# A change to a kernel

A Trainium2 kernel in raw Bass for eight cores. Each change is traced through the code before it is run; then its result is given, and at the end why.

## The inputs

From the reference program:

~~~python
kernel_name = 'mk_seq_preln_d1_jaxref_1024_e77b6c'
~~~

The reference program's inputs, by name, type and shape, before any split over the cores:

~~~text
L0_attn_x: float32 [8, 4096, 1024]
L0_attn_norm_weight: float32 [1024]
L0_attn_w_qkv: float32 [384, 1024]
L0_attn_temperature: float32 [8, 1, 1]
L0_attn_w_out: float32 [1024, 128]
L0_ffn_W_Q: float32 [1024, 1024]
L0_ffn_W_K: float32 [1024, 1024]
L0_ffn_W_O: float32 [1024, 1024]
L0_ffn_W_inv: float32 [1024, 1024]
L0_ffn_V_fwd: float32 [8, 1024, 64]
L0_ffn_W_fwd: float32 [8, 1024, 64]
L0_ffn_U_fwd: float32 [8, 1024, 64]
L0_ffn_b_fwd: float32 [8, 1024]
L0_ffn_V_inv: float32 [8, 1024, 64]
L0_ffn_W_inv_exp: float32 [8, 1024, 64]
L0_ffn_U_inv: float32 [8, 1024, 64]
L0_ffn_b_inv: float32 [8, 1024]
L0_ffn_router_w1: float32 [1024, 1024]
L0_ffn_router_b1: float32 [1024]
L0_ffn_router_w2: float32 [8, 1024]
L0_ffn_router_b2: float32 [8]
L0_ffn_alpha_bi: float32 []
L0_ffn_expert_bias: float32 [8]
~~~

## The kernel

This version passes the check below.

~~~python
import numpy as np
import concourse.bass as bass
import concourse.mybir as mybir
from concourse.bass_utils import run_bass_kernel_spmd
F32 = mybir.dt.float32
BF16 = mybir.dt.bfloat16
AF = mybir.ActivationFunctionType
ALU = mybir.AluOpType
AX = mybir.AxisListType
D = 1024
T = 4096
NCH = 8
HEADS = 8
KEXP = 8
KR = 512
TILE = 512
NT = T // TILE
EPS_LN = 1e-5
EPS_RMS = 1e-6
def _pack_cm(m):
    r, c = m.shape
    return np.ascontiguousarray(
        m.reshape(r // 128, 128, c).transpose(1, 0, 2).reshape(128, -1))
def _tiles(xb):
    return np.ascontiguousarray(
        xb.reshape(NT, TILE, NCH, 128).transpose(0, 3, 2, 1).reshape(NT * 128, NCH * TILE))
def _host_prep(inp):
    g = {k: np.asarray(v, dtype=np.float32) for k, v in inp.items()}
    w = {}
    xs = [_tiles(g["L0_attn_x"][b]) for b in range(8)]
    w["wqkvT"] = _pack_cm(np.ascontiguousarray(g["L0_attn_w_qkv"].T))
    w["woutT"] = _pack_cm(np.ascontiguousarray(g["L0_attn_w_out"].T))
    w["WQ"] = _pack_cm(g["L0_ffn_W_Q"])
    w["WK"] = _pack_cm(g["L0_ffn_W_K"])
    w["WIN"] = _pack_cm(g["L0_ffn_W_inv"])
    w["WINT"] = _pack_cm(np.ascontiguousarray(g["L0_ffn_W_inv"].T))
    w["R1T"] = _pack_cm(np.ascontiguousarray(g["L0_ffn_router_w1"].T))
    w["WOT"] = _pack_cm(np.ascontiguousarray(g["L0_ffn_W_O"].T))
    for name, key in (("Vf", "V_fwd"), ("Wf", "W_fwd"), ("Vix", "W_inv_exp"), ("Wiy", "V_inv")):
        w[name] = _pack_cm(g["L0_ffn_" + key].transpose(1, 0, 2).reshape(D, KR))
    u = np.concatenate([g["L0_ffn_U_fwd"].transpose(1, 0, 2).reshape(D, KR),
                        g["L0_ffn_U_inv"].transpose(1, 0, 2).reshape(D, KR)], axis=1)
    w["U"] = _pack_cm(u)
    w["bT"] = _pack_cm(np.concatenate([g["L0_ffn_b_fwd"].T, g["L0_ffn_b_inv"].T], axis=1))
    r2t = _pack_cm(np.ascontiguousarray(g["L0_ffn_router_w2"].T)).reshape(128, NCH, KEXP)
    r2 = np.zeros((128, 2, NCH, 128), dtype=np.float32)
    r2[:, 0, :, 0:8] = r2t
    r2[:, 1, :, 8:16] = r2t
    w["R2"] = r2.reshape(128, -1)
    w["gamma"] = np.ascontiguousarray(g["L0_attn_norm_weight"].reshape(NCH, 128).T)
    w["r1b"] = np.ascontiguousarray(g["L0_ffn_router_b1"].reshape(NCH, 128).T)
    w["temp"] = np.ascontiguousarray(np.repeat(g["L0_attn_temperature"].reshape(8), 16).reshape(128, 1))
    w["r2b"] = np.ascontiguousarray(np.tile(g["L0_ffn_router_b2"].reshape(8), 2).reshape(16, 1))
    w["eb"] = np.ascontiguousarray(np.tile(g["L0_ffn_expert_bias"].reshape(8), 2).reshape(16, 1))
    alpha = g["L0_ffn_alpha_bi"].reshape(1)
    w["alpha"] = np.ascontiguousarray(np.repeat(alpha, 128).reshape(128, 1))
    w["alpha16"] = np.concatenate([np.ones(8, np.float32), np.repeat(alpha, 8)]).reshape(16, 1)
    w["ident"] = np.eye(128, dtype=np.float32)
    mask = np.full((128, 128), -30000.0, dtype=np.float32)
    for h in range(HEADS):
        mask[16 * h:16 * h + 16, 16 * h:16 * h + 16] = 0.0
    w["mask"] = mask
    nv = np.zeros((128, NT, 4, 2), dtype=np.float32)
    for blk in range(32):
        nv[:, blk // 4, blk % 4, :] = (1.0 / (blk * 128 + np.arange(128) + 1.0))[:, None]
    w["nvinv"] = nv.reshape(128, -1)
    esel = np.zeros((128, NCH, 128), dtype=np.float32)
    for kc in range(NCH):
        for p in range(128):
            esel[2 * kc + p // 64, kc, p] = 1.0
    w["Esel"] = esel.reshape(128, -1)
    return xs, w
FOLD = {"UO": 0, "hF": 16, "vF": 32, "M": 40, "hI": 56, "vI": 72, "C": 80, "BF": 88, "BI": 96, "end": 104}
def rch(ap_, c, w=TILE):
    return ap_[:, c * w:(c + 1) * w]
def vslot(s, what, k):
    first = 8 if s + 1 < NT else 0
    base = 40 * s
    if what == "proj":
        return base + k
    if what == "out":
        return base + first + 24 + k
    pair = first + (2 * k if k < 4 else 8 + 4 * (k - 4))
    if what == "yw":
        return base + pair
    if what == "xv":
        return base + pair + 1
    return base + first + 8 + 4 * (k // 2) + 2 + k % 2
def build_program():
    nc = bass.Bass("TRN2", target_bir_lowering=False)
    dx = nc.dram_tensor("xT", [NT * 128, NCH * TILE], F32, kind="ExternalInput").ap()
    dout = nc.dram_tensor("outT", [NT * 128, NCH * TILE], F32, kind="ExternalOutput").ap()
    dw = {}
    for name, shape in [
        ("wqkvT", [128, NCH * 384]), ("woutT", [128, 1024]),
        ("WQ", [128, NCH * D]), ("WK", [128, NCH * D]), ("WIN", [128, NCH * D]),
        ("WINT", [128, NCH * D]), ("R1T", [128, NCH * D]), ("WOT", [128, NCH * D]),
        ("U", [128, NCH * D]), ("bT", [128, NCH * 16]), ("R2", [128, 2 * NCH * 128]),
        ("Vf", [128, NCH * KR]), ("Wf", [128, NCH * KR]),
        ("Vix", [128, NCH * KR]), ("Wiy", [128, NCH * KR]),
        ("gamma", [128, 8]), ("r1b", [128, 8]), ("temp", [128, 1]),
        ("r2b", [16, 1]), ("eb", [16, 1]), ("alpha", [128, 1]), ("alpha16", [16, 1]),
        ("ident", [128, 128]), ("mask", [128, 128]), ("nvinv", [128, NT * 8]),
        ("Esel", [128, NCH * 128]),
    ]:
        dw[name] = nc.dram_tensor(name, shape, F32, kind="ExternalInput").ap()
    def sb(name, shape, dtype):
        return nc.alloc_sbuf_tensor(name, shape, dtype).ap()
    AhF = sb("AhF", [128, NCH * D], BF16)
    AhI = sb("AhI", [128, NCH * D], BF16)
    AvF = sb("AvF", [128, NCH * KR], BF16)
    AvI = sb("AvI", [128, NCH * KR], BF16)
    R1Tb = nc.alloc_sbuf_tensor("R1Tb", [128, NCH * D], BF16)
    Bfi = R1Tb.ap()
    R1Tb = R1Tb.ap()
    BF, BI = Bfi[:, 0:NCH * KR], Bfi[:, NCH * KR:2 * NCH * KR]
    UO = sb("UO", [128, NCH * D], BF16)
    vfm = sb("vfm", [128, T], BF16)
    WATb = sb("WATb", [128, D], BF16)
    R2b = sb("R2b", [128, 2 * NCH * 128], BF16)
    Eselb = sb("Eselb", [128, NCH * 128], BF16)
    bO = sb("bO", [128, D], BF16)
    wfm = sb("wfm", [128, TILE], BF16)
    m2b = sb("m2b", [128, TILE], F32)
    varb = sb("varb", [128, TILE], F32)
    ssb = [sb("ssb0", [128, TILE], F32), sb("ssb1", [128, TILE], F32)]
    bTb = sb("bTb", [128, NCH * 16], BF16)
    identb = sb("identb", [128, 128], BF16)
    identf = sb("identf", [128, 128], F32)
    nvinvS = sb("nvinvS", [128, NT * 8], F32)
    negid = sb("negid", [128, 128], BF16)
    invd = sb("invd", [128, 128], BF16)
    ones1F = sb("ones1F", [1, 128], F32)
    rkrow = sb("rkrow", [1, 128], F32)
    onesCol = sb("onesCol", [128, 1], F32)
    epsA = sb("epsA", [128, 1], F32)
    epsB = sb("epsB", [128, 1], F32)
    gammaS = sb("gammaS", [128, 8], F32)
    r1bS = sb("r1bS", [128, 8], F32)
    tempS = sb("tempS", [128, 1], F32)
    ethS = sb("ethS", [128, 1], F32)
    r2bS = sb("r2bS", [16, 1], F32)
    ebS = sb("ebS", [16, 1], F32)
    bias2 = sb("bias2", [16, 1], F32)
    alphaS = sb("alphaS", [128, 1], F32)
    alpha16 = sb("alpha16S", [16, 1], F32)
    nqk = sb("nqk", [128, 2 * NT], F32)
    sqn = sb("sqn", [128, 2], F32)
    rqk = sb("rqk", [128, 2], F32)
    sclq = sb("sclq", [128, 1], F32)
    smx1 = sb("smx1", [128, 1], F32)
    smx2 = sb("smx2", [128, 1], F32)
    carry = sb("carry", [128, NCH], F32)
    smxM = sb("smxM", [128, 8], F32)
    sumM = sb("sumM", [128, 8], F32)
    smxQ = sb("smxQ", [128, 8], F32)
    wts = sb("wts", [128, 64], BF16)
    SBUF_TOP = 229344
    base = (nc._sbuf_addr_for_side("left") + 31) // 32 * 32
    KB = 1024
    def at(name, shape, dtype, off):
        size = int(np.prod(shape[1:])) * mybir.dt.size(dtype)
        assert base + off + size <= SBUF_TOP, (name, base + off + size - SBUF_TOP)
        return nc.alloc_sbuf_tensor_at(name, shape, dtype, offset=base + off).ap()
    Ub = at("Ub", [128, NCH * D], BF16, 0)
    WINTb = at("WINTb", [128, NCH * D], BF16, 0)
    WINb = at("WINb", [128, NCH * D], BF16, 0)
    WOTb = at("WOTb", [128, NCH * D], BF16, 16 * KB)
    Vfb = at("Vfb", [128, NCH * KR], BF16, 16 * KB)
    Wiyb = at("Wiyb", [128, NCH * KR], BF16, 16 * KB)
    Vixb = at("Vixb", [128, NCH * KR], BF16, 24 * KB)
    Wfb = at("Wfb", [128, NCH * KR], BF16, 24 * KB)
    WQb = at("WQb", [128, NCH * D], BF16, 32 * KB)
    WKb = at("WKb", [128, NCH * D], BF16, 32 * KB)
    Mb = at("Mb", [128, NCH * D], BF16, 48 * KB)
    Cb = at("Cb", [128, NCH * KR], BF16, 48 * KB)
    x16 = [at(f"x16_{i}", [128, NCH * TILE], BF16, (48 + 8 * i) * KB) for i in range(4)]
    xsq = at("xsq", [128, NCH * TILE], BF16, 80 * KB)
    wqc = at("wqc", [128, NCH * 384], BF16, 88 * KB)
    wqf = at("wqf", [128, NCH * 384], F32, 36 * KB)
    qk = [at(f"qk{i}", [128, 2 * TILE], BF16, (32 + 2 * i) * KB) for i in range(2)]
    trs = [at(f"trs{i}", [128, 1024], BF16, (36 + 2 * i) * KB) for i in range(2)]
    nsqj = at("nsqj", [128, TILE], BF16, 40 * KB)
    woutb = at("woutb", [128, D], BF16, 48 * KB)
    maskS = at("maskS", [128, 128], F32, 50 * KB)
    simsb = at("simsb", [128, 128], F32, 51 * KB)
    colsb = at("colsb", [128, 128], F32, 52 * KB)
    Ab = at("Ab", [128, 128], BF16, 53 * KB)
    ybuf = [at("ybuf0", [128, NCH * TILE], F32, 64 * KB),
            at("ybuf1", [128, NCH * TILE], F32, 0),
            at("ybuf2", [128, NCH * TILE], F32, 16 * KB)]
    cumS = at("cumS", [128, NCH * TILE], F32, 32 * KB)
    P2 = at("P2", [128, NCH * TILE], BF16, 48 * KB)
    yn = [at("yn0", [128, NCH * TILE], BF16, 88 * KB), at("yn1", [128, NCH * TILE], BF16, 56 * KB)]
    ysq0 = at("ysq0", [128, NCH * TILE], BF16, 80 * KB)
    hsb = [at(f"hsb{i}", [128, TILE], BF16, (80 + i) * KB) for i in range(3)]
    lgsb = at("lgsb", [16, TILE], BF16, 83 * KB)
    bank = [nc.alloc_psum_tensor(f"pb{i}", [128, 512], F32).ap() for i in range(8)]
    bank16 = [x.bitcast(BF16) for x in bank]
    names = (
        "ld_wqkv", "ld_gamma", "ld_temp", "ld_mask", "ld_identf", "ld_r1b", "ld_r2b", "ld_eb",
        "ld_alpha", "ld_alpha16", "ld_nvinv", "ld_identb", "ld_wout", "ld_R2", "ld_Esel", "ld_bT",
        "ld_U", "ld_WOT", "ld_WQ", "ld_R1T", "ld_WINT", "ld_Vf", "ld_Vix", "ld_WIN", "ld_Wiy",
        "ld_WK", "ld_Wf", "x_in0", "x_in1", "x_in2", "x_in3", "y_in0", "y_in1", "y_in2", "out_st",
        "consts", "wq_g", "wq_mean", "wq_c", "a_negm", "a_msq", "a_sq", "a_m2", "a_var", "a_ln", "a_s",
        "a_qkv", "a_ev", "a_tr", "a_trs", "a_gram", "a_nsq",
        "eth", "n_sum", "n_sqrt", "n_max", "n_rec", "n_scl", "t_rk", "rk_row", "t_col", "colsb",
        "s_scale", "s_mask", "s_max", "s_exp", "s_sum", "s_rec", "s_A", "t_wat", "wat",
        "t_bO", "bO", "bias2", "fold_mm", "fold_a", "fold_v", "proj0", "res0",
        "cast", "sq", "negm", "msq", "m2", "var", "ln", "rstd", "cen", "norm",
        "h_mm", "gelu", "lg_mm", "lg_ev", "lt", "smax", "ssub", "sexp", "ssum", "srec", "snv", "wts",
        "wt", "wfm", "v_mm", "v_ev", "carry",
    )
    S = {n: nc.alloc_semaphore(n) for n in names}
    def tensor_program(e):
        def column_sums(t_bank, lhs, src, done):
            for c in range(NCH):
                i = e.matmul(bank[t_bank], lhs, rch(src, c), start=(c == 0), stop=(c == NCH - 1))
            i.then_inc(done, 1)
        def a_stats(t):
            b0 = 2 * (t % 2)
            e.wait_ge(S[f"x_in{t % 4}"], 16 * (t // 4 + 1))
            if t >= 2:
                e.wait_ge(S["a_var"], t - 1)
            column_sums(b0, negid, x16[t % 4], S["a_negm"])
            e.wait_ge(S["a_sq"], t + 1)
            column_sums(b0 + 1, invd, xsq, S["a_msq"])
        def a_qkv(t):
            for oc in range(3):
                g = 3 * t + oc
                if g >= 2:
                    e.wait_ge(S["a_ev"], g - 1)
                for c in range(NCH):
                    i = e.matmul(bank[4 + g % 2], wqc[:, c * 384 + oc * 128:c * 384 + (oc + 1) * 128],
                                 rch(x16[t % 4], c), start=(c == 0), stop=(c == NCH - 1))
                i.then_inc(S["a_qkv"], 1)
        def a_transpose(t):
            e.wait_ge(S["a_ev"], 3 * t + 2)
            if t >= 1:
                e.wait_ge(S["a_trs"], t)
            for k in range(4):
                e.transpose(bank16[6][:, k * 256:k * 256 + 128],
                            qk[t % 2][:, k * 128:(k + 1) * 128], identb)
                i = e.transpose(bank16[6][:, k * 256 + 128:k * 256 + 256],
                                qk[t % 2][:, TILE + k * 128:TILE + (k + 1) * 128], identb)
            i.then_inc(S["a_tr"], 1)
        def a_gram(t):
            e.wait_ge(S["a_trs"], t + 1)
            for k in range(4):
                i = e.matmul(bank[7][:, 0:128], trs[t % 2][:, k * 256:k * 256 + 128],
                             trs[t % 2][:, k * 256 + 128:k * 256 + 256],
                             start=(t == 0 and k == 0), stop=(t == NT - 1 and k == 3))
            i.then_inc(S["a_gram"], 1)
        e.wait_ge(S["consts"], 1)
        a_stats(0)
        e.wait_ge(S["wq_g"], NCH)
        for c in range(NCH):
            i = e.matmul(bank[4][:, 0:384], invd, wqc[:, c * 384:(c + 1) * 384], start=(c == 0),
                         stop=(c == NCH - 1))
        i.then_inc(S["wq_mean"], 1)
        a_stats(1)
        e.wait_ge(S["wq_c"], NCH)
        e.wait_ge(S["ld_identb"], 16)
        for t in range(NT):
            a_qkv(t)
            if t >= 1:
                a_gram(t - 1)
            if t + 2 < NT:
                a_stats(t + 2)
            a_transpose(t)
        a_gram(NT - 1)
        def fold_group(g, lhs, lw, lo, rhs, rw, ro):
            if g >= 4:
                e.wait_ge(S["fold_a" if g % 2 == 0 else "fold_v"], (g - 4) // 2 + 1)
            for c in range(NCH):
                i = e.matmul(bank[g % 4], lhs[:, c * lw + lo:c * lw + lo + 128],
                             rhs[:, c * rw + ro:c * rw + ro + 512], start=(c == 0),
                             stop=(c == NCH - 1))
            i.then_inc(S["fold_mm"], 1)
        def fold_wide(name, k0, k1, lhs, rhs):
            for k in range(k0, k1):
                fold_group(FOLD[name] + k, lhs, D, (k // 2) * 128, rhs, D, (k % 2) * 512)
        def fold_narrow(name, lhs, rhs):
            for k in range(NCH):
                fold_group(FOLD[name] + k, lhs, D, k * 128, rhs, KR, 0)
        e.wait_ge(S["a_var"], NT)
        e.wait_ge(S["ld_U"], 16)
        e.wait_ge(S["ld_WOT"], 16)
        fold_wide("UO", 0, 6, Ub, WOTb)
        e.wait_ge(S["n_rec"], 1)
        e.wait_ge(S["ld_identf"], 16)
        e.wait_ge(S["a_ev"], 3 * NT)
        e.transpose(bank[4][0:1, 0:128], rqk[:, 1:2], identf).then_inc(S["t_rk"], 1)
        fold_wide("UO", 6, 10, Ub, WOTb)
        e.wait_ge(S["rk_row"], 1)
        e.matmul(bank[5][:, 0:128], ones1F, rkrow, start=True, stop=True).then_inc(S["t_col"], 1)
        fold_wide("UO", 10, 16, Ub, WOTb)
        e.wait_ge(S["ld_bT"], 16)
        e.wait_ge(S["colsb"], 1)
        for half in range(2):
            for c in range(NCH):
                i = e.matmul(bank[4 + half][0:16, :], bTb[:, c * 16:(c + 1) * 16],
                             WOTb[:, c * D + half * 512:c * D + (half + 1) * 512], start=(c == 0),
                             stop=(c == NCH - 1))
            i.then_inc(S["t_bO"], 1)
        e.wait_ge(S["ld_WQ"], 16)
        e.wait_ge(S["ld_R1T"], 16)
        fold_wide("hF", 0, 2, WQb, R1Tb)
        e.wait_ge(S["s_A"], 1)
        e.wait_ge(S["ld_wout"], 16)
        for half in range(2):
            e.matmul(bank[6 + half], Ab, woutb[:, half * 512:(half + 1) * 512], start=True,
                     stop=True).then_inc(S["t_wat"], 1)
        fold_wide("hF", 2, 6, WQb, R1Tb)
        e.wait_ge(S["wat"], 2)
        e.wait_ge(S["bO"], 2)
        for oc in range(NCH):
            if oc >= 2:
                e.wait_ge(S["res0"], oc - 1)
            e.matmul(bank[4 + oc % 2], WATb[:, oc * 128:(oc + 1) * 128], vfm[:, 0:TILE], start=True,
                     stop=True).then_inc(S["proj0"], 1)
            fold_wide("hF", 6 + oc, 7 + oc, WQb, R1Tb)
        fold_wide("hF", 14, 16, WQb, R1Tb)
        e.wait_ge(S["ld_Vf"], 16)
        fold_narrow("vF", WQb, Vfb)
        e.wait_ge(S["ld_WINT"], 16)
        fold_wide("M", 0, 8, WINTb, WQb)
        e.wait_ge(S["cast"], NCH)
        column_sums(6, negid, yn[0], S["negm"])
        e.wait_ge(S["sq"], NCH)
        column_sums(7, invd, ysq0, S["msq"])
        fold_wide("M", 8, 16, WINTb, WQb)
        e.wait_ge(S["fold_a"], FOLD["hI"] // 2)
        e.wait_ge(S["fold_v"], FOLD["hI"] // 2)
        fold_wide("hI", 0, 16, Mb, R1Tb)
        e.wait_ge(S["ld_Vix"], 16)
        fold_narrow("vI", Mb, Vixb)
        e.wait_ge(S["ld_WIN"], 16)
        e.wait_ge(S["ld_Wiy"], 16)
        fold_narrow("C", WINb, Wiyb)
        e.wait_ge(S["ld_WK"], 16)
        e.wait_ge(S["ld_Wf"], 16)
        fold_narrow("BF", WKb, Wfb)
        e.wait_ge(S["fold_a"], FOLD["BF"] // 2)
        e.wait_ge(S["fold_v"], FOLD["BF"] // 2)
        fold_narrow("BI", WKb, Cb)
        def v_bank(g):
            if g >= 3:
                e.wait_ge(S["v_ev"], g - 2)
            return 3 + g % 3
        def h_group(s, br, jc):
            n = 16 * s + (8 if br else 0) + jc
            if n >= 2:
                e.wait_ge(S["gelu"], n - 1)
            w = AhI if br else AhF
            for c in range(NCH):
                i = e.matmul(bank[n % 2], w[:, c * D + jc * 128:c * D + (jc + 1) * 128],
                             rch(yn[s % 2], c), start=(c == 0), stop=(c == NCH - 1))
            i.then_inc(S["h_mm"], 1)
        def logits(s, k):
            n = 16 * s + k
            e.wait_ge(S["gelu"], n + 1)
            if k == 0 and s >= 1:
                e.wait_ge(S["wfm"], s)
            e.matmul(bank[2], rch(R2b, k, 128), hsb[n % 3], start=(k == 0),
                     stop=(k == 15)).then_inc(S["lg_mm"], 1)
        def proj(s, oc):
            k = v_bank(vslot(s - 1, "proj", oc))
            e.matmul(bank[k], WATb[:, oc * 128:(oc + 1) * 128], vfm[:, s * TILE:(s + 1) * TILE],
                     start=True, stop=True).then_inc(S["v_mm"], 1)
        def stats(s):
            e.wait_ge(S["cast"], NCH * (s + 1))
            e.wait_ge(S["norm"], NCH * s)
            column_sums(6, negid, yn[s % 2], S["negm"])
            e.wait_ge(S["sq"], NCH * (s + 1))
            column_sums(7, invd, P2, S["msq"])
        def branch_mm(s, what, kc):
            k = v_bank(vslot(s, what, kc))
            wide = (BF, BI) if what == "yw" else (AvF, AvI)
            w = wide[kc // 4]
            for c in range(NCH):
                i = e.matmul(bank[k], w[:, c * KR + (kc % 4) * 128:c * KR + (kc % 4 + 1) * 128],
                             rch(yn[s % 2], c), start=(c == 0), stop=(c == NCH - 1))
            i.then_inc(S["v_mm"], 1)
        def spread(s, kc):
            k = v_bank(vslot(s, "wr", kc))
            e.matmul(bank[k], rch(Eselb, kc, 128), wfm, start=True, stop=True).then_inc(S["v_mm"], 1)
        def out_group(s, dc):
            k = v_bank(vslot(s, "out", dc))
            e.matmul(bank[k], bO[:, dc * 128:(dc + 1) * 128], wfm, start=True, stop=False)
            for kc in range(NCH):
                if dc == 0:
                    e.wait_ge(S["v_ev"], vslot(s, "wr", kc) + 1)
                i = e.matmul(bank[k], UO[:, kc * D + dc * 128:kc * D + (dc + 1) * 128], rch(P2, kc),
                             start=False, stop=(kc == NCH - 1))
            i.then_inc(S["v_mm"], 1)
        e.wait_ge(S["ld_R2"], 16)
        e.wait_ge(S["ld_Esel"], 16)
        e.wait_ge(S["fold_a"], FOLD["end"] // 2)
        e.wait_ge(S["fold_v"], FOLD["end"] // 2)
        for s in range(NT):
            e.wait_ge(S["norm"], NCH * (s + 1))
            for jc in range(NCH):
                h_group(s, 0, jc)
                if jc >= 1:
                    logits(s, jc - 1)
                if s + 1 < NT:
                    proj(s + 1, jc)
            for jc in range(NCH):
                h_group(s, 1, jc)
                logits(s, 7 + jc)
            if s + 1 < NT:
                stats(s + 1)
            logits(s, 15)
            for kc in range(NCH):
                branch_mm(s, "yw", kc)
                branch_mm(s, "xv", kc)
                if kc == 0:
                    e.wait_ge(S["lg_ev"], s + 1)
                    for k in range(4):
                        i = e.transpose(bank16[2][:, k * 16:(k + 1) * 16],
                                        lgsb[:, k * 128:(k + 1) * 128], identb[0:16, 0:16])
                    i.then_inc(S["lt"], 1)
                if kc == 3:
                    e.wait_ge(S["wts"], s + 1)
                    for k in range(4):
                        i = e.transpose(bank16[2][0:16, k * 128:(k + 1) * 128],
                                        wts[:, k * 16:(k + 1) * 16], identb)
                    i.then_inc(S["wt"], 1)
                if kc == 4:
                    e.wait_ge(S["wfm"], s + 1)
                if kc >= 4:
                    spread(s, 2 * (kc - 4))
                    spread(s, 2 * (kc - 4) + 1)
            for dc in range(NCH):
                out_group(s, dc)
    def vector_program(e):
        for ap_, val in ((negid, -1.0 / 1024.0), (invd, 1.0 / 1024.0), (ones1F, 1.0), (onesCol, 1.0),
                         (epsA, EPS_LN * EPS_RMS), (epsB, EPS_LN), (wfm, 0.0), (bO, 0.0)):
            i = e.memset(ap_, val)
        i.then_inc(S["consts"], 1)
        e.wait_ge(S["ld_wqkv"], 16)
        e.wait_ge(S["ld_gamma"], 16)
        for c in range(NCH):
            e.tensor_scalar_mul(rch(wqc, c, 384), rch(wqf, c, 384),
                                gammaS[:, c:c + 1]).then_inc(S["wq_g"], 1)
        e.wait_ge(S["wq_mean"], 1)
        for c in range(NCH):
            e.scalar_tensor_tensor(rch(wqc, c, 384), rch(wqf, c, 384), gammaS[:, c:c + 1],
                                   bank[4][:, 0:384], ALU.mult,
                                   ALU.subtract).then_inc(S["wq_c"], 1)
        def a_var(t):
            e.wait_ge(S["a_msq"], t + 1)
            e.wait_ge(S["a_m2"], t + 1)
            if t >= 1:
                e.wait_ge(S["a_ln"], t)
            e.tensor_sub(varb, bank[2 * (t % 2) + 1], m2b).then_inc(S["a_var"], 1)
        def a_qkv(t):
            e.wait_ge(S["a_s"], t + 1)
            for oc in range(3):
                g = 3 * t + oc
                e.wait_ge(S["a_qkv"], g + 1)
                if oc < 2 and t >= 2:
                    e.wait_ge(S["a_tr"], t - 1)
                    e.wait_ge(S["a_nsq"], 2 * (t - 2) + oc + 1)
                dst = vfm[:, t * TILE:(t + 1) * TILE] if oc == 2 else rch(qk[t % 2], oc)
                e.tensor_mul(dst, bank[4 + g % 2], ssb[t % 2]).then_inc(S["a_ev"], 1)
        def a_trs(t):
            e.wait_ge(S["a_tr"], t + 1)
            if t >= 2:
                e.wait_ge(S["a_gram"], t - 1)
            e.tensor_copy(trs[t % 2], bank16[6]).then_inc(S["a_trs"], 1)
        a_var(0)
        for t in range(NT):
            if t + 1 < NT:
                a_var(t + 1)
            a_qkv(t)
            a_trs(t)
        def fold_ev(g):
            e.wait_ge(S["fold_mm"], g + 1)
            if FOLD["UO"] + 8 <= g < FOLD["hF"]:
                e.wait_ge(S["ld_alpha"], 16)
                e.tensor_scalar_mul(fold_dst(g), bank[g % 4], alphaS).then_inc(S["fold_v"], 1)
            else:
                e.tensor_copy(fold_dst(g), bank[g % 4]).then_inc(S["fold_v"], 1)
        e.wait_ge(S["a_nsq"], 2 * NT)
        e.reduce_sum(sqn, nqk.rearrange("p (s t) -> p s t", s=2), AX.X).then_inc(S["n_sum"], 1)
        e.wait_ge(S["n_sqrt"], 1)
        e.tensor_scalar_max(rqk, rqk, 1e-12).then_inc(S["n_max"], 1)
        e.wait_ge(S["n_max"], 1)
        e.reciprocal(rqk, rqk).then_inc(S["n_rec"], 1)
        e.wait_ge(S["n_rec"], 1)
        e.wait_ge(S["eth"], 1)
        e.tensor_mul(sclq, rqk[:, 0:1], ethS).then_inc(S["n_scl"], 1)
        for g in (1, 3, 5, 7, 9):
            fold_ev(g)
        e.wait_ge(S["colsb"], 1)
        e.wait_ge(S["n_scl"], 1)
        e.wait_ge(S["a_gram"], NT)
        e.scalar_tensor_tensor(simsb, bank[7][:, 0:128], sclq, colsb, ALU.mult,
                               ALU.mult).then_inc(S["s_scale"], 1)
        e.wait_ge(S["s_scale"], 1)
        e.wait_ge(S["ld_mask"], 16)
        e.tensor_add(simsb, simsb, maskS).then_inc(S["s_mask"], 1)
        e.wait_ge(S["s_mask"], 1)
        e.reduce_max(smx1, simsb, AX.X, negate=True).then_inc(S["s_max"], 1)
        fold_ev(11)
        e.wait_ge(S["s_exp"], 1)
        e.reduce_sum(smx2, simsb, AX.X).then_inc(S["s_sum"], 1)
        e.wait_ge(S["s_sum"], 1)
        e.reciprocal(smx2, smx2).then_inc(S["s_rec"], 1)
        e.wait_ge(S["s_rec"], 1)
        e.tensor_scalar_mul(Ab, simsb, smx2).then_inc(S["s_A"], 1)
        for g in (13, 15, 17):
            fold_ev(g)
        for half in range(2):
            e.wait_ge(S["t_wat"], half + 1)
            e.tensor_copy(WATb[:, half * 512:(half + 1) * 512],
                          bank[6 + half]).then_inc(S["wat"], 1)
        e.wait_ge(S["ld_r2b"], 16)
        e.wait_ge(S["ld_eb"], 16)
        e.tensor_add(bias2, r2bS, ebS).then_inc(S["bias2"], 1)
        fold_ev(19)
        fold_ev(21)
        e.wait_ge(S["y_in0"], 16)
        for oc in range(NCH):
            e.wait_ge(S["proj0"], oc + 1)
            e.tensor_add(rch(ybuf[0], oc), rch(ybuf[0], oc), bank[4 + oc % 2]).then_inc(S["res0"], 1)
            if oc % 2 == 1:
                fold_ev(22 + oc)
        for g in range(31, 49, 2):
            fold_ev(g)
        e.wait_ge(S["msq"], 1)
        e.wait_ge(S["m2"], 1)
        e.tensor_sub(varb, bank[7], m2b).then_inc(S["var"], 1)
        def centre(s, c):
            e.tensor_add(rch(yn[s % 2], c), rch(ybuf[s % 3], c), bank[6]).then_inc(S["cen"], 1)
        def normalise(s, c):
            e.wait_ge(S["cen"], NCH * s + c + 1)
            e.tensor_mul(rch(yn[s % 2], c), rch(yn[s % 2], c), ssb[0]).then_inc(S["norm"], 1)
        for c in range(NCH):
            fold_ev(49 + 2 * c)
            centre(0, c)
        e.wait_ge(S["rstd"], 1)
        for c in range(NCH):
            fold_ev(65 + 2 * c)
            normalise(0, c)
        for g in range(81, FOLD["end"], 2):
            fold_ev(g)
        def residual(s, oc):
            g = vslot(s - 1, "proj", oc)
            e.wait_ge(S["v_mm"], g + 1)
            y = rch(ybuf[s % 3], oc)
            e.tensor_add(y, y, bank[3 + g % 3]).then_inc(S["v_ev"], 1)
        def scan(s, kc):
            g = vslot(s, "yw", kc)
            n = NCH * s + kc
            e.wait_ge(S["v_mm"], g + 1)
            if s >= 1:
                e.wait_ge(S["carry"], n - 7)
            e.tensor_tensor_scan(rch(cumS, kc), onesCol.broadcast_to([128, TILE]), bank[3 + g % 3],
                                 carry[:, kc:kc + 1] if s > 0 else 0.0, ALU.mult,
                                 ALU.add).then_inc(S["v_ev"], 1)
            e.wait_ge(S["v_ev"], g + 1)
            e.tensor_copy(carry[:, kc:kc + 1],
                          rch(cumS, kc)[:, TILE - 1:TILE]).then_inc(S["carry"], 1)
        def product(s, kc):
            g = vslot(s, "xv", kc)
            e.wait_ge(S["v_mm"], g + 1)
            e.wait_ge(S["carry"], NCH * s + kc + 1)
            e.tensor_mul(rch(cumS, kc), rch(cumS, kc), bank[3 + g % 3]).then_inc(S["v_ev"], 1)
        def weighted(s, kc):
            g = vslot(s, "wr", kc)
            e.wait_ge(S["v_mm"], g + 1)
            e.wait_ge(S["v_ev"], vslot(s, "xv", kc) + 1)
            e.tensor_mul(rch(P2, kc), rch(cumS, kc), bank[3 + g % 3]).then_inc(S["v_ev"], 1)
        w8 = wts.rearrange("p (g e) -> p g e", e=8)
        def softmax_front(s):
            src = bank16[2][:, 0:64].rearrange("p (g e) -> p g e", e=8)
            e.wait_ge(S["lt"], s + 1)
            e.reduce_max(smxM, src, AX.X, negate=True).then_inc(S["smax"], 1)
            e.wait_ge(S["smax"], s + 1)
            e.tensor_add(w8, src, smxM.unsqueeze(2).broadcast_to([128, 8, 8])).then_inc(S["ssub"], 1)
        def softmax_back(s):
            e.wait_ge(S["sexp"], s + 1)
            e.reduce_sum(sumM, w8, AX.X).then_inc(S["ssum"], 1)
            e.wait_ge(S["ssum"], s + 1)
            e.reciprocal(sumM, sumM).then_inc(S["srec"], 1)
            e.wait_ge(S["srec"], s + 1)
            e.tensor_mul(smxQ, nvinvS[:, s * 8:(s + 1) * 8], sumM).then_inc(S["snv"], 1)
            e.wait_ge(S["snv"], s + 1)
            e.tensor_mul(w8, w8, smxQ.unsqueeze(2).broadcast_to([128, 8, 8])).then_inc(S["wts"], 1)
        e.wait_ge(S["ld_nvinv"], 16)
        e.wait_ge(S["bias2"], 1)
        for s in range(NT):
            more = s + 1 < NT
            if more:
                e.wait_ge(S[f"y_in{(s + 1) % 3}"], 16 * ((s + 1) // 3 + 1))
                for oc in range(NCH):
                    residual(s + 1, oc)
            e.wait_ge(S["lg_mm"], 16 * (s + 1))
            e.tensor_scalar_add(lgsb, bank[2][0:16, :], bias2).then_inc(S["lg_ev"], 1)
            for kc in range(NCH):
                scan(s, kc)
                product(s, kc)
                if kc == 0:
                    softmax_front(s)
                    if more:
                        e.wait_ge(S["msq"], s + 2)
                        e.wait_ge(S["m2"], s + 2)
                        e.wait_ge(S["ln"], s + 1)
                        e.tensor_sub(varb, bank[7], m2b).then_inc(S["var"], 1)
                if kc == 1:
                    softmax_back(s)
                if more and kc < 4:
                    centre(s + 1, 2 * kc)
                    centre(s + 1, 2 * kc + 1)
                if kc >= 4:
                    weighted(s, 2 * (kc - 4))
                    weighted(s, 2 * (kc - 4) + 1)
            if more:
                e.wait_ge(S["rstd"], s + 2)
            for dc in range(NCH):
                g = vslot(s, "out", dc)
                e.wait_ge(S["v_mm"], g + 1)
                y = rch(ybuf[s % 3], dc)
                e.tensor_add(y, y, bank[3 + g % 3]).then_inc(S["v_ev"], 1)
                if more and dc < 4:
                    normalise(s + 1, 2 * dc)
                    normalise(s + 1, 2 * dc + 1)
    def fold_dst(g):
        for name, dst, wide in (("BI", BI, False), ("BF", BF, False), ("C", Cb, False),
                                ("vI", AvI, False), ("hI", AhI, True), ("M", Mb, True),
                                ("vF", AvF, False), ("hF", AhF, True), ("UO", UO, True)):
            if g >= FOLD[name]:
                return rch(dst, g - FOLD[name])
    def scalar_program(e):
        def a_sq(t):
            e.wait_ge(S[f"x_in{t % 4}"], 16 * (t // 4 + 1))
            if t >= 1:
                e.wait_ge(S["a_msq"], t)
            e.activation(xsq, x16[t % 4], AF.Square).then_inc(S["a_sq"], 1)
        def a_scale(t):
            e.wait_ge(S["a_negm"], t + 1)
            if t >= 1:
                e.wait_ge(S["a_s"], t)
            e.activation(m2b, bank[2 * (t % 2)], AF.Square).then_inc(S["a_m2"], 1)
            e.wait_ge(S["a_var"], t + 1)
            e.activation(m2b, varb, AF.Ln, bias=epsA, scale=1.0 + EPS_RMS).then_inc(S["a_ln"], 1)
            e.wait_ge(S["a_ln"], t + 1)
            if t >= 2:
                e.wait_ge(S["a_ev"], 3 * (t - 1))
            e.activation(ssb[t % 2], m2b, AF.Exp, scale=-0.5).then_inc(S["a_s"], 1)
        def a_norms(t):
            for side in range(2):
                e.wait_ge(S["a_ev"], 3 * t + side + 1)
                if t + side >= 1:
                    e.wait_ge(S["a_nsq"], 2 * t + side)
                e.activation(nsqj, rch(qk[t % 2], side), AF.Square,
                             accum_out=nqk[:, side * NT + t:side * NT + t + 1]).then_inc(S["a_nsq"], 1)
        e.wait_ge(S["consts"], 1)
        a_sq(0)
        e.wait_ge(S["ld_temp"], 16)
        e.activation(ethS, tempS, AF.Exp).then_inc(S["eth"], 1)
        a_scale(0)
        a_sq(1)
        e.wait_ge(S["wq_c"], NCH)
        for t in range(NT):
            if t + 1 < NT:
                a_scale(t + 1)
            if t + 2 < NT:
                a_sq(t + 2)
            a_norms(t)
        def fold_ev(g):
            e.wait_ge(S["fold_mm"], g + 1)
            if FOLD["UO"] + 8 <= g < FOLD["hF"]:
                e.wait_ge(S["ld_alpha"], 16)
                e.activation(fold_dst(g), bank[g % 4], AF.Copy, scale=alphaS).then_inc(S["fold_a"], 1)
            else:
                e.copy(fold_dst(g), bank[g % 4]).then_inc(S["fold_a"], 1)
        e.wait_ge(S["n_sum"], 1)
        e.activation(rqk, sqn, AF.Sqrt).then_inc(S["n_sqrt"], 1)
        for g in (0, 2, 4):
            fold_ev(g)
        e.wait_ge(S["t_rk"], 1)
        e.copy(rkrow, bank[4][0:1, 0:128]).then_inc(S["rk_row"], 1)
        for g in (6, 8):
            fold_ev(g)
        e.wait_ge(S["t_col"], 1)
        e.copy(colsb, bank[5][:, 0:128]).then_inc(S["colsb"], 1)
        fold_ev(10)
        e.wait_ge(S["s_max"], 1)
        e.activation(simsb, simsb, AF.Exp, bias=smx1).then_inc(S["s_exp"], 1)
        for g in (12, 14):
            fold_ev(g)
        e.wait_ge(S["ld_alpha16"], 16)
        for half in range(2):
            e.wait_ge(S["t_bO"], half + 1)
            e.activation(bO[0:16, half * 512:(half + 1) * 512], bank[4 + half][0:16, :], AF.Copy,
                         scale=alpha16).then_inc(S["bO"], 1)
        for g in range(16, 30, 2):
            fold_ev(g)
        for c in range(NCH):
            fold_ev(30 + 2 * c)
            e.wait_ge(S["res0"], c + 1)
            e.copy(rch(yn[0], c), rch(ybuf[0], c)).then_inc(S["cast"], 1)
            e.activation(rch(ysq0, c), rch(ybuf[0], c), AF.Square).then_inc(S["sq"], 1)
        fold_ev(46)
        def mean_square(s):
            e.wait_ge(S["negm"], s + 1)
            e.activation(m2b, bank[6], AF.Square).then_inc(S["m2"], 1)
        def scale(s):
            e.wait_ge(S["var"], s + 1)
            e.activation(m2b, varb, AF.Ln, bias=epsB).then_inc(S["ln"], 1)
            e.wait_ge(S["ln"], s + 1)
            e.wait_ge(S["norm"], NCH * s)
            e.activation(ssb[0], m2b, AF.Exp, scale=-0.5).then_inc(S["rstd"], 1)
        mean_square(0)
        fold_ev(48)
        scale(0)
        for g in range(50, FOLD["end"], 2):
            fold_ev(g)
        def gelu(s, k):
            n = 16 * s + k
            e.wait_ge(S["h_mm"], n + 1)
            if n >= 3:
                e.wait_ge(S["lg_mm"], n - 2)
            e.activation(hsb[n % 3], bank[n % 2], AF.Gelu,
                         bias=r1bS[:, k % 8:k % 8 + 1]).then_inc(S["gelu"], 1)
        e.wait_ge(S["ld_r1b"], 16)
        for s in range(NT):
            more = s + 1 < NT
            for jc in range(NCH):
                gelu(s, jc)
                if more and jc >= 1:
                    e.wait_ge(S["v_ev"], vslot(s, "proj", jc - 1) + 1)
                    e.copy(rch(yn[(s + 1) % 2], jc - 1), rch(ybuf[(s + 1) % 3], jc - 1)).then_inc(S["cast"], 1)
            for jc in range(NCH):
                gelu(s, 8 + jc)
                if more:
                    if jc == 0:
                        e.wait_ge(S["v_ev"], vslot(s, "proj", 7) + 1)
                        e.copy(rch(yn[(s + 1) % 2], 7), rch(ybuf[(s + 1) % 3], 7)).then_inc(S["cast"], 1)
                        e.wait_ge(S["msq"], s + 1)
                    e.activation(rch(P2, jc), rch(ybuf[(s + 1) % 3], jc),
                                 AF.Square).then_inc(S["sq"], 1)
            if more:
                mean_square(s + 1)
            e.wait_ge(S["ssub"], s + 1)
            e.activation(wts, wts, AF.Exp).then_inc(S["sexp"], 1)
            if more:
                scale(s + 1)
            e.wait_ge(S["wt"], s + 1)
            e.copy(wfm[0:16, :], bank16[2][0:16, 0:TILE]).then_inc(S["wfm"], 1)
    def sync_program(e):
        for dst, name in ((wqf, "wqkvT"), (gammaS, "gamma"), (tempS, "temp"), (identf, "ident"),
                          (alphaS, "alpha"), (alpha16, "alpha16"), (r1bS, "r1b"),
                          (r2bS, "r2b"), (ebS, "eb"), (nvinvS, "nvinv")):
            key = {"wqkvT": "ld_wqkv", "ident": "ld_identf"}.get(name, "ld_" + name)
            e.dma_start(out=dst, in_=dw[name]).then_inc(S[key], 16)
        def load(s):
            e.dma_start(out=ybuf[s % 3], in_=dx[s * 128:(s + 1) * 128, :]).then_inc(S[f"y_in{s % 3}"], 16)
        e.wait_ge(S["a_qkv"], 3 * NT)
        e.wait_ge(S["a_sq"], NT)
        e.dma_start(out=maskS, in_=dw["mask"]).then_inc(S["ld_mask"], 16)
        load(0)
        e.wait_ge(S["fold_mm"], FOLD["BF"])
        load(1)
        e.wait_ge(S["fold_mm"], FOLD["BI"])
        load(2)
        for s in range(NT):
            for q in range(4):
                e.wait_ge(S["v_ev"], vslot(s, "out", 2 * q + 1) + 1)
                e.dma_start(out=dout[s * 128:(s + 1) * 128, q * 1024:(q + 1) * 1024],
                            in_=ybuf[s % 3][:, q * 1024:(q + 1) * 1024]).then_inc(S["out_st"], 16)
            if s + 3 < NT or s == NT - 1:
                e.wait_ge(S["out_st"], 64 * (s + 1))
            if s + 3 < NT:
                load(s + 3)
    def gpsimd_program(e):
        def load(dst, name, key):
            e.dma_start(out=dst, in_=dw[name]).then_inc(S[key], 16)
        def x_load(t):
            if t >= 4:
                e.wait_ge(S["a_qkv"], 3 * (t - 3))
                e.wait_ge(S["a_sq"], t - 3)
            e.dma_start(out=x16[t % 4], in_=dx[t * 128:(t + 1) * 128, :]).then_inc(S[f"x_in{t % 4}"], 16)
        for t in range(4):
            x_load(t)
            if t == 0:
                load(identb, "ident", "ld_identb")
        for t in range(4, NT):
            x_load(t)
        load(Ub, "U", "ld_U")
        load(WOTb, "WOT", "ld_WOT")
        load(bTb, "bT", "ld_bT")
        load(R1Tb, "R1T", "ld_R1T")
        e.wait_ge(S["a_qkv"], 3 * NT)
        e.wait_ge(S["a_sq"], NT)
        load(woutb, "woutT", "ld_wout")
        e.wait_ge(S["a_gram"], NT)
        e.wait_ge(S["a_nsq"], 2 * NT)
        load(WQb, "WQ", "ld_WQ")
        load(R2b, "R2", "ld_R2")
        load(Eselb, "Esel", "ld_Esel")
        e.wait_ge(S["t_bO"], 2)
        load(Vfb, "Vf", "ld_Vf")
        load(WINTb, "WINT", "ld_WINT")
        load(Vixb, "Vix", "ld_Vix")
        e.wait_ge(S["fold_mm"], FOLD["M"])
        load(Wiyb, "Wiy", "ld_Wiy")
        e.wait_ge(S["fold_mm"], FOLD["hI"])
        load(WINb, "WIN", "ld_WIN")
        load(WKb, "WK", "ld_WK")
        e.wait_ge(S["fold_mm"], FOLD["C"])
        load(Wfb, "Wf", "ld_Wf")
    with nc.Block() as block:
        block.tensor(tensor_program)
        block.vector(vector_program)
        block.scalar(scalar_program)
        block.sync(sync_program)
        block.gpsimd(gpsimd_program)
    return nc
def kernel(**inputs):
    xs, w = _host_prep(inputs)
    nc = build_program()
    in_maps = []
    for b in range(8):
        m = {"xT": xs[b]}
        m.update(w)
        in_maps.append(m)
    r = run_bass_kernel_spmd(nc, in_maps, core_ids=list(range(8)))
    outs = []
    for b in range(8):
        o = np.asarray(r.results[b]["outT"], dtype=np.float32)
        outs.append(o.reshape(NT, 128, NCH, TILE).transpose(0, 3, 2, 1).reshape(T, D))
    return np.ascontiguousarray(np.stack(outs, axis=0))
~~~

## The check

Each version is built for the chip and then run in the instruction-level simulator with its race detector on. The run must end, and the outputs must be finite and agree with the reference within bounds. A version can fail by a data race, a semaphore race, a deadlock, NaN or inf, wrong values, a read of memory that it has not written, or a refusal by the build. The simulator fills memory that was never written with NaN and refuses most reads of bytes that still belong to an earlier tile.

## Change 1, to the kernel above

~~~diff
--- before.py
+++ after.py
@@ -33,7 +33,6 @@
     w["WQ"] = _pack_cm(g["L0_ffn_W_Q"])
     w["WK"] = _pack_cm(g["L0_ffn_W_K"])
     w["WIN"] = _pack_cm(g["L0_ffn_W_inv"])
-    w["WINT"] = _pack_cm(np.ascontiguousarray(g["L0_ffn_W_inv"].T))
     w["R1T"] = _pack_cm(np.ascontiguousarray(g["L0_ffn_router_w1"].T))
     w["WOT"] = _pack_cm(np.ascontiguousarray(g["L0_ffn_W_O"].T))
     for name, key in (("Vf", "V_fwd"), ("Wf", "W_fwd"), ("Vix", "W_inv_exp"), ("Wiy", "V_inv")):
@@ -70,7 +69,7 @@
             esel[2 * kc + p // 64, kc, p] = 1.0
     w["Esel"] = esel.reshape(128, -1)
     return xs, w
-FOLD = {"UO": 0, "hF": 16, "vF": 32, "M": 40, "hI": 56, "vI": 72, "C": 80, "BF": 88, "BI": 96, "end": 104}
+FOLD = {"UO": 0, "N": 16, "VX": 32, "C": 40, "vF": 48, "vI": 56, "hF": 64, "hI": 80, "BF": 96, "BI": 104, "end": 112}
 def rch(ap_, c, w=TILE):
     return ap_[:, c * w:(c + 1) * w]
 def vslot(s, what, k):
@@ -94,7 +93,7 @@
     for name, shape in [
         ("wqkvT", [128, NCH * 384]), ("woutT", [128, 1024]),
         ("WQ", [128, NCH * D]), ("WK", [128, NCH * D]), ("WIN", [128, NCH * D]),
-        ("WINT", [128, NCH * D]), ("R1T", [128, NCH * D]), ("WOT", [128, NCH * D]),
+        ("R1T", [128, NCH * D]), ("WOT", [128, NCH * D]),
         ("U", [128, NCH * D]), ("bT", [128, NCH * 16]), ("R2", [128, 2 * NCH * 128]),
         ("Vf", [128, NCH * KR]), ("Wf", [128, NCH * KR]),
         ("Vix", [128, NCH * KR]), ("Wiy", [128, NCH * KR]),
@@ -163,17 +162,17 @@
         assert base + off + size <= SBUF_TOP, (name, base + off + size - SBUF_TOP)
         return nc.alloc_sbuf_tensor_at(name, shape, dtype, offset=base + off).ap()
     Ub = at("Ub", [128, NCH * D], BF16, 0)
-    WINTb = at("WINTb", [128, NCH * D], BF16, 0)
-    WINb = at("WINb", [128, NCH * D], BF16, 0)
+    WQb = at("WQb", [128, NCH * D], BF16, 0)
     WOTb = at("WOTb", [128, NCH * D], BF16, 16 * KB)
-    Vfb = at("Vfb", [128, NCH * KR], BF16, 16 * KB)
-    Wiyb = at("Wiyb", [128, NCH * KR], BF16, 16 * KB)
-    Vixb = at("Vixb", [128, NCH * KR], BF16, 24 * KB)
-    Wfb = at("Wfb", [128, NCH * KR], BF16, 24 * KB)
-    WQb = at("WQb", [128, NCH * D], BF16, 32 * KB)
+    Vixb = at("Vixb", [128, NCH * KR], BF16, 16 * KB)
+    Wiyb = at("Wiyb", [128, NCH * KR], BF16, 24 * KB)
+    Cb = at("Cb", [128, NCH * KR], BF16, 16 * KB)
+    Vfb = at("Vfb", [128, NCH * KR], BF16, 24 * KB)
+    WINb = at("WINb", [128, NCH * D], BF16, 32 * KB)
     WKb = at("WKb", [128, NCH * D], BF16, 32 * KB)
-    Mb = at("Mb", [128, NCH * D], BF16, 48 * KB)
-    Cb = at("Cb", [128, NCH * KR], BF16, 48 * KB)
+    Nb = at("Nb", [128, NCH * D], BF16, 48 * KB)
+    Wfb = at("Wfb", [128, NCH * KR], BF16, 80 * KB)
+    VXb = AhI[:, 0:NCH * KR]
     x16 = [at(f"x16_{i}", [128, NCH * TILE], BF16, (48 + 8 * i) * KB) for i in range(4)]
     xsq = at("xsq", [128, NCH * TILE], BF16, 80 * KB)
     wqc = at("wqc", [128, NCH * 384], BF16, 88 * KB)
@@ -200,7 +199,7 @@
     names = (
         "ld_wqkv", "ld_gamma", "ld_temp", "ld_mask", "ld_identf", "ld_r1b", "ld_r2b", "ld_eb",
         "ld_alpha", "ld_alpha16", "ld_nvinv", "ld_identb", "ld_wout", "ld_R2", "ld_Esel", "ld_bT",
-        "ld_U", "ld_WOT", "ld_WQ", "ld_R1T", "ld_WINT", "ld_Vf", "ld_Vix", "ld_WIN", "ld_Wiy",
+        "ld_U", "ld_WOT", "ld_WQ", "ld_R1T", "ld_Vf", "ld_Vix", "ld_WIN", "ld_Wiy",
         "ld_WK", "ld_Wf", "x_in0", "x_in1", "x_in2", "x_in3", "y_in0", "y_in1", "y_in2", "out_st",
         "consts", "wq_g", "wq_mean", "wq_c", "a_negm", "a_msq", "a_sq", "a_m2", "a_var", "a_ln", "a_s",
         "a_qkv", "a_ev", "a_tr", "a_trs", "a_gram", "a_nsq",
@@ -303,15 +302,15 @@
                              WOTb[:, c * D + half * 512:c * D + (half + 1) * 512], start=(c == 0),
                              stop=(c == NCH - 1))
             i.then_inc(S["t_bO"], 1)
-        e.wait_ge(S["ld_WQ"], 16)
+        e.wait_ge(S["ld_WIN"], 16)
         e.wait_ge(S["ld_R1T"], 16)
-        fold_wide("hF", 0, 2, WQb, R1Tb)
+        fold_wide("N", 0, 2, WINb, R1Tb)
         e.wait_ge(S["s_A"], 1)
         e.wait_ge(S["ld_wout"], 16)
         for half in range(2):
             e.matmul(bank[6 + half], Ab, woutb[:, half * 512:(half + 1) * 512], start=True,
                      stop=True).then_inc(S["t_wat"], 1)
-        fold_wide("hF", 2, 6, WQb, R1Tb)
+        fold_wide("N", 2, 6, WINb, R1Tb)
         e.wait_ge(S["wat"], 2)
         e.wait_ge(S["bO"], 2)
         for oc in range(NCH):
@@ -319,30 +318,25 @@
                 e.wait_ge(S["res0"], oc - 1)
             e.matmul(bank[4 + oc % 2], WATb[:, oc * 128:(oc + 1) * 128], vfm[:, 0:TILE], start=True,
                      stop=True).then_inc(S["proj0"], 1)
-            fold_wide("hF", 6 + oc, 7 + oc, WQb, R1Tb)
-        fold_wide("hF", 14, 16, WQb, R1Tb)
-        e.wait_ge(S["ld_Vf"], 16)
-        fold_narrow("vF", WQb, Vfb)
-        e.wait_ge(S["ld_WINT"], 16)
-        fold_wide("M", 0, 8, WINTb, WQb)
+            fold_wide("N", 6 + oc, 7 + oc, WINb, R1Tb)
+        fold_wide("N", 14, 16, WINb, R1Tb)
+        e.wait_ge(S["ld_Vix"], 16)
+        fold_narrow("VX", WINb, Vixb)
         e.wait_ge(S["cast"], NCH)
         column_sums(6, negid, yn[0], S["negm"])
         e.wait_ge(S["sq"], NCH)
         column_sums(7, invd, ysq0, S["msq"])
-        fold_wide("M", 8, 16, WINTb, WQb)
-        e.wait_ge(S["fold_a"], FOLD["hI"] // 2)
-        e.wait_ge(S["fold_v"], FOLD["hI"] // 2)
-        fold_wide("hI", 0, 16, Mb, R1Tb)
-        e.wait_ge(S["ld_Vix"], 16)
-        fold_narrow("vI", Mb, Vixb)
-        e.wait_ge(S["ld_WIN"], 16)
         e.wait_ge(S["ld_Wiy"], 16)
         fold_narrow("C", WINb, Wiyb)
+        e.wait_ge(S["ld_WQ"], 16)
+        e.wait_ge(S["ld_Vf"], 16)
+        fold_narrow("vF", WQb, Vfb)
+        fold_narrow("vI", WQb, VXb)
+        fold_wide("hF", 0, 16, WQb, R1Tb)
+        fold_wide("hI", 0, 16, WQb, Nb)
         e.wait_ge(S["ld_WK"], 16)
         e.wait_ge(S["ld_Wf"], 16)
         fold_narrow("BF", WKb, Wfb)
-        e.wait_ge(S["fold_a"], FOLD["BF"] // 2)
-        e.wait_ge(S["fold_v"], FOLD["BF"] // 2)
         fold_narrow("BI", WKb, Cb)
         def v_bank(g):
             if g >= 3:
@@ -478,7 +472,7 @@
             a_trs(t)
         def fold_ev(g):
             e.wait_ge(S["fold_mm"], g + 1)
-            if FOLD["UO"] + 8 <= g < FOLD["hF"]:
+            if FOLD["UO"] + 8 <= g < FOLD["N"]:
                 e.wait_ge(S["ld_alpha"], 16)
                 e.tensor_scalar_mul(fold_dst(g), bank[g % 4], alphaS).then_inc(S["fold_v"], 1)
             else:
@@ -528,7 +522,7 @@
             e.tensor_add(rch(ybuf[0], oc), rch(ybuf[0], oc), bank[4 + oc % 2]).then_inc(S["res0"], 1)
             if oc % 2 == 1:
                 fold_ev(22 + oc)
-        for g in range(31, 49, 2):
+        for g in range(31, 41, 2):
             fold_ev(g)
         e.wait_ge(S["msq"], 1)
         e.wait_ge(S["m2"], 1)
@@ -539,13 +533,13 @@
             e.wait_ge(S["cen"], NCH * s + c + 1)
             e.tensor_mul(rch(yn[s % 2], c), rch(yn[s % 2], c), ssb[0]).then_inc(S["norm"], 1)
         for c in range(NCH):
-            fold_ev(49 + 2 * c)
+            fold_ev(41 + 2 * c)
             centre(0, c)
         e.wait_ge(S["rstd"], 1)
         for c in range(NCH):
-            fold_ev(65 + 2 * c)
+            fold_ev(57 + 2 * c)
             normalise(0, c)
-        for g in range(81, FOLD["end"], 2):
+        for g in range(73, FOLD["end"], 2):
             fold_ev(g)
         def residual(s, oc):
             g = vslot(s - 1, "proj", oc)
@@ -629,9 +623,8 @@
                     normalise(s + 1, 2 * dc)
                     normalise(s + 1, 2 * dc + 1)
     def fold_dst(g):
-        for name, dst, wide in (("BI", BI, False), ("BF", BF, False), ("C", Cb, False),
-                                ("vI", AvI, False), ("hI", AhI, True), ("M", Mb, True),
-                                ("vF", AvF, False), ("hF", AhF, True), ("UO", UO, True)):
+        for name, dst in (("BI", BI), ("BF", BF), ("hI", AhI), ("hF", AhF), ("vI", AvI), ("vF", AvF),
+                          ("C", Cb), ("VX", VXb), ("N", Nb), ("UO", UO)):
             if g >= FOLD[name]:
                 return rch(dst, g - FOLD[name])
     def scalar_program(e):
@@ -673,7 +666,7 @@
             a_norms(t)
         def fold_ev(g):
             e.wait_ge(S["fold_mm"], g + 1)
-            if FOLD["UO"] + 8 <= g < FOLD["hF"]:
+            if FOLD["UO"] + 8 <= g < FOLD["N"]:
                 e.wait_ge(S["ld_alpha"], 16)
                 e.activation(fold_dst(g), bank[g % 4], AF.Copy, scale=alphaS).then_inc(S["fold_a"], 1)
             else:
@@ -698,14 +691,13 @@
             e.wait_ge(S["t_bO"], half + 1)
             e.activation(bO[0:16, half * 512:(half + 1) * 512], bank[4 + half][0:16, :], AF.Copy,
                          scale=alpha16).then_inc(S["bO"], 1)
-        for g in range(16, 30, 2):
+        for g in range(16, 24, 2):
             fold_ev(g)
         for c in range(NCH):
-            fold_ev(30 + 2 * c)
+            fold_ev(24 + 2 * c)
             e.wait_ge(S["res0"], c + 1)
             e.copy(rch(yn[0], c), rch(ybuf[0], c)).then_inc(S["cast"], 1)
             e.activation(rch(ysq0, c), rch(ybuf[0], c), AF.Square).then_inc(S["sq"], 1)
-        fold_ev(46)
         def mean_square(s):
             e.wait_ge(S["negm"], s + 1)
             e.activation(m2b, bank[6], AF.Square).then_inc(S["m2"], 1)
@@ -716,9 +708,9 @@
             e.wait_ge(S["norm"], NCH * s)
             e.activation(ssb[0], m2b, AF.Exp, scale=-0.5).then_inc(S["rstd"], 1)
         mean_square(0)
-        fold_ev(48)
+        fold_ev(40)
         scale(0)
-        for g in range(50, FOLD["end"], 2):
+        for g in range(42, FOLD["end"], 2):
             fold_ev(g)
         def gelu(s, k):
             n = 16 * s + k
@@ -766,7 +758,7 @@
         load(0)
         e.wait_ge(S["fold_mm"], FOLD["BF"])
         load(1)
-        e.wait_ge(S["fold_mm"], FOLD["BI"])
+        e.wait_ge(S["fold_mm"], FOLD["end"])
         load(2)
         for s in range(NT):
             for q in range(4):
@@ -800,19 +792,17 @@
         load(woutb, "woutT", "ld_wout")
         e.wait_ge(S["a_gram"], NT)
         e.wait_ge(S["a_nsq"], 2 * NT)
-        load(WQb, "WQ", "ld_WQ")
+        load(WINb, "WIN", "ld_WIN")
         load(R2b, "R2", "ld_R2")
         load(Eselb, "Esel", "ld_Esel")
         e.wait_ge(S["t_bO"], 2)
+        load(Vixb, "Vix", "ld_Vix")
+        load(Wiyb, "Wiy", "ld_Wiy")
+        load(WQb, "WQ", "ld_WQ")
+        e.wait_ge(S["fold_mm"], FOLD["vF"])
         load(Vfb, "Vf", "ld_Vf")
-        load(WINTb, "WINT", "ld_WINT")
-        load(Vixb, "Vix", "ld_Vix")
-        e.wait_ge(S["fold_mm"], FOLD["M"])
-        load(Wiyb, "Wiy", "ld_Wiy")
-        e.wait_ge(S["fold_mm"], FOLD["hI"])
-        load(WINb, "WIN", "ld_WIN")
         load(WKb, "WK", "ld_WK")
-        e.wait_ge(S["fold_mm"], FOLD["C"])
+        e.wait_ge(S["msq"], 1)
         load(Wfb, "Wf", "ld_Wf")
     with nc.Block() as block:
         block.tensor(tensor_program)
~~~

### Trace

1. The hunks in order.
   - Host prep and the DRAM list lose `WINT`.
   - `FOLD` becomes UO 0, N 16, VX 32, C 40, vF 48, vI 56, hF 64, hI 80, BF 96, BI 104, end 112.
   - SBUF offsets: WQb 0; Vixb 16K; Wiyb 24K; Cb 16K; Vfb 24K; WINb and WKb 32K; Nb 48K to 64K; Wfb 80K. VXb is the first 8 KiB of AhI.
   - Semaphore `ld_WINT` goes.
   - Tensor folds are reordered to N, VX, C, vF, vI, hF, hI, BF, BI; two fold_a/fold_v waits go.
   - Vector and scalar evacuation ranges shift, and `fold_dst` is rewritten.
   - Sync `load(2)` waits for fold_mm 112. The gpsimd loads are reordered, with waits on fold_mm 48 and `msq`.

2. Algebra. A fold computes lhs.T @ rhs. Before, M = W_inv·W_Q, hI = M.T·R1T and vI = M.T·Vix. Now N = W_inv.T·R1T with hI = W_Q.T·N, and VX = W_inv.T·Vix with vI = W_Q.T·VX. These are the same products. `fold_narrow` reads rhs width KR, and VXb holds 8 × 512 columns in that layout. The values agree.

3. Evacuation counts. Scalar takes 0..14, 16..22, 24..38, 40, then 42..110: all 56 even groups. Vector takes 1..21, 23..29, 31..39, 41..55, 57..71, 73..111: all 56 odd groups. The final waits on `FOLD["end"] // 2` = 56 are met. The alpha test `8 <= g < 16` is unchanged.

4. Progress around proj0. At oc=2 the tensor queue wants res0 ≥ 1. Vector adds residual 0 after fold_ev(21), whose matmul (N 5) precedes the proj loop. Scalar's fold_ev(24) needs N 8, issued after proj oc=2, which needs only that res0. At oc=7, group 29 needs fold_v ≥ 13, so group 25, which vector evacuates after residual 3. The last cast follows fold_ev(38), and tensor waits `cast` only after VX group 39 is issued. Group 39 needs group 35 evacuated by vector, which is in 31..39 and needs nothing later. No cycle here.

5. Progress around the norm statistics. Vector waits msq and m2 after group 39. Tensor issues both column sums before C. Scalar runs mean_square before fold_ev(40). Group 44 needs 40 evacuated, which follows mean_square only. Scalar's scale(0) needs var, which vector reaches. The gpsimd waits, fold_mm 48 and msq 1, are reached without vF. This also progresses.

6. Overlaps at 0..32K. WQb replaces Ub after t_bO 2, and the in-order matmuls on Ub precede it. Vixb and Wiyb replace WOTb under the same wait. Cb over Vixb: group 40's evacuation waits fold_mm 41, after every VX matmul. Vfb over Wiyb waits fold_mm 48, after C. ybuf1 over WQb waits fold_mm 96, after hI; ybuf2 waits 112, after BI. All are closed by those waits.

7. Overlaps at 32K and 80K. WKb over WINb follows fold_mm 48, and C is WINb's last reader. WINb's load waits for a_gram NT and a_nsq 2·NT, which cover trs and nsqj. Wfb over ysq0 waits msq 1, so ysq0 has been read. hsb is written only after h_mm, later than BF. Closed.

8. The removed fold waits: do vI, hI and BI read finished evacuations? Group 56 waits fold_a ≥ 27, covering even groups to 52, so VX 32..39 is complete; group 57 does the same for odd groups, and group 55 already covered odd groups to 51. Group 80 covers N, and group 104 covers C. hI's writes into AhI chunk 0 wait fold_mm 81, after the vI matmuls. The four-bank throttle replaces the removed waits.

9. Nb at 48K is now written early. Who else holds those bytes? Among others, `woutb` is 48K to 50K, maskS 50K, simsb 51K, colsb 52K, Ab 53K. The old Mb there began at group 40; N begins at group 16. `rch(Nb, k)` is 512 bf16 columns, 1 KiB, so group 16 writes 48K to 49K, which is `woutb[:, 0:512]`. Group 17 writes 49K to 50K, `woutb[:, 512:1024]`.

10. Is woutb dead by then? The tensor order is `fold_wide("N", 0, 2, WINb, R1Tb)`, then `wait_ge(S["s_A"], 1)` and `ld_wout`, then two matmuls `Ab, woutb[...]` that increment `t_wat`. So fold_mm reaches 17 and 18 before woutb is read. Scalar, after t_bO, runs `for g in range(16, 24, 2): fold_ev(g)`; fold_ev(16) waits only fold_mm ≥ 17. Nothing on scalar waits for t_wat or wat before that. Its write to 48K to 49K is unordered against the tensor read of woutb half 0.

11. Vector runs `for g in (13, 15, 17): fold_ev(g)` right after s_A and before `e.wait_ge(S["t_wat"], half + 1)`. fold_ev(17) writes 49K to 50K, needing only fold_mm ≥ 18, while tensor reads woutb half 1 after s_A. This too is unordered.

12. Could something order it indirectly? Group 16's bank reuse makes group 20 wait for its evacuation, which orders evacuation before a later matmul, not after t_wat. The Trainium skill's overview says engines run in parallel and synchronize only through semaphores, so queue positions on different engines give nothing. The race stands.

13. The neighbouring scratch. Groups 18 and later are issued after the t_wat matmuls, and those follow s_A. So their writes over maskS, simsb, colsb and Ab come after the reads of mask, sims and col; fold_mm ≥ 19 from the in-order tensor queue also covers Ab. Only groups 16 and 17 are exposed.

14. Weighing. The unordered writes of N 0 and N 1 over woutb exist in the dependency graph on every schedule, so the race detector should report them. If the write lands first, WAT would also be wrong, but that comes after the race. No deadlock, build fault or unwritten read was found. The forecast is a data race on the bytes at 48K to 50K, between `fold_ev(16)`/`fold_ev(17)` and the woutb matmuls.

Verdict before the run: it fails with a data race (chance of passing: 4 in 100).

### Result

The version read memory that it had not written, or went out of bounds.

~~~text
RuntimeError: Attempt to read data for sbuf tensor woutb_66 (id: 76) accessed memory that's potentially conflicting with
  - Nb_52 (line 163, 
~~~

## Trying a fix

Steps 9 to 11 found this fault: woutb_66 is the 48K tensor read after s_A, and Nb_52, allocated on line 163, takes its bytes through groups 16 and 17. The message is cut after that line number. Issuing both groups after the woutb matmuls orders both evacuations.

~~~diff
--- before.py
+++ after.py
@@ -305,5 +305,4 @@
         e.wait_ge(S["ld_WIN"], 16)
         e.wait_ge(S["ld_R1T"], 16)
-        fold_wide("N", 0, 2, WINb, R1Tb)
         e.wait_ge(S["s_A"], 1)
         e.wait_ge(S["ld_wout"], 16)
@@ -311,5 +310,5 @@
             e.matmul(bank[6 + half], Ab, woutb[:, half * 512:(half + 1) * 512], start=True,
                      stop=True).then_inc(S["t_wat"], 1)
-        fold_wide("N", 2, 6, WINb, R1Tb)
+        fold_wide("N", 0, 6, WINb, R1Tb)
         e.wait_ge(S["wat"], 2)
         e.wait_ge(S["bO"], 2)
~~~

The evacuations of groups 16 and 17 wait for fold_mm 17 and 18, which now follow both woutb reads in the tensor queue. Progress holds: s_A needs fold_ev(11) and s_exp, neither of which needs group 16. Group 17 needs group 13's evacuation, which vector does after s_A. Counts and space stay unchanged. A second overlap hidden behind this one is the remaining risk, though the other regions recount clean. Chance of passing: 90 in 100.

The patched version passed the check.

The pass confirms that issuing N 0 and N 1 behind both `t_wat` matmuls removes the refused read; the patched version was not run on a chip. It cures the fault and keeps the change's new fold order. It gives up issuing group 16 before `s_A`. Group 17 could not be issued before `s_A` in the failed version either, because it waits for `fold_ev(13)`. Another place, not run, is a `t_wat` 1 wait before `fold_ev(16)` on scalar and a `t_wat` 2 wait before `fold_ev(17)` on vector.

## Why change 1 failed

The rule comes from the check: most reads of bytes that still belong to an earlier tile are refused, and after an N evacuation the bytes belong to `Nb`. In the passing kernel the first write there after woutb's load was the evacuation of group 40, whose matmuls stand behind tensor's `wat` 2 wait. A chip could be harmed: the Trainium skill's overview says engines synchronize only through semaphores, so WAT could be built from N's values (not run).

The trace in hindsight. Steps 9 to 11 reached the true pair and overlap. Step 14 went wrong by ranking the outcome: "the race detector should report them. If the write lands first, WAT would also be wrong, but that comes after the race." It assumed that the detector speaks before the read is refused, and it did not work out which access comes first.

The printed code makes that order likely. Group 17 waits for fold_v (17-4)//2+1 = 7, so it follows `fold_ev(13)`, which follows `s_A`. Its eight 512-column matmuls then stand between fold_mm 17 and the first `t_wat` matmul, while scalar has `fold_ev(16)` next after `bO`. That write is thus very likely to land before the read.

Step 12's missing order is still real. In the patched version fold_mm 17 and 18 come after both `t_wat` matmuls, so half 1 is ordered before the evacuations as well, although the bytes still overlap.

To carry over. When a reordered fold writes an aliased buffer earlier, list every other name on those bytes and its last read, and check that something orders the overwrite after that read. If nothing does and the overwrite is likely to land first, this simulator may refuse the read, even where the pair is also an unordered race.
